# A change to a kernel

A Trainium2 kernel in raw Bass. Each change is traced through the code before it is run; then its result is given, and at the end why.

## The inputs

The reference program's inputs, by name, type and shape:

~~~text
L0_attn_x: float32 [32, 256, 128]
L0_attn_ln_w: float32 [128]
L0_attn_ln_b: float32 [128]
L0_attn_wq: float32 [16, 128, 8]
L0_attn_wk: float32 [16, 128, 8]
L0_attn_wv: float32 [16, 128, 8]
L0_attn_wo: float32 [128, 128]
L0_ffn_W: float32 [128, 128]
L0_ffn_b: float32 [128]
L0_ffn_lora_down: float32 [4, 100]
L0_ffn_lora_up: float32 [50, 4]
L0_ffn_down_aux: float32 [100, 128]
L0_ffn_up_aux: float32 [128, 50]
~~~

## The kernel

This version passes the check below.

~~~python
from contextlib import ExitStack
import concourse.bass as bass
from concourse import mybir
F32 = mybir.dt.float32
BF16 = mybir.dt.bfloat16
ALU = mybir.AluOpType
ACT = mybir.ActivationFunctionType
P = 128
BATCHES, SEQ, D = 32, 256, 128
HEADS = 16
HD = D // HEADS
NB = SEQ // P
PARTS = 3
PART_ROWS = PARTS * HD
SPLIT_ROWS = PARTS * PART_ROWS
SCORE_ROWS = SPLIT_ROWS + PARTS
GROUP = 4
GROUPS = HEADS // GROUP
HALF = HEADS // 2
VW = P // GROUP
PW = SEQ + P
EPS = 1e-5
SCALE = float(HD) ** -0.5
LOWEST = -3.0e38
RING = 3
FIRST, LAST = -3, BATCHES + 2
LOOP_FROM = 4
LOOP_TO = LOOP_FROM + (BATCHES - 4 - LOOP_FROM) // RING * RING
RANK, DDIM, UDIM = 4, 100, 50
class Iteration:
    def __init__(self, eng, base, u, cache):
        self.eng, self.base, self.u, self.cache = eng, base, u, cache
        self.static = isinstance(base, int)
    def runs(self, offset):
        return not self.static or 0 <= self.base + self.u + offset < BATCHES
    def batch(self, offset):
        return self.base + (self.u + offset)
    def ring(self, offset):
        return ((self.base if self.static else LOOP_FROM) + self.u + offset) % RING
    def done(self, offset, per=1):
        c = self.u + offset + 1
        if self.static:
            return max(0, per * (self.base + c))
        if (c, per) not in self.cache:
            self.cache[c, per] = self.eng.snap((self.base + c) * per if per > 1 else self.base + c)
        return self.cache[c, per]
def iterate(eng, step):
    for it in range(FIRST, LOOP_FROM):
        step(Iteration(eng, it, 0, {}))
    with eng.Fori(LOOP_FROM, LOOP_TO - RING + 1, RING) as base:
        cache = {}
        for u in range(RING):
            step(Iteration(eng, base, u, cache))
    for it in range(LOOP_TO, LAST + 1):
        step(Iteration(eng, it, 0, {}))
def build(nc, x, ln_w, ln_b, wq, wk, wv, wo, w_t, bias, down_t, up_t, down_aux, up_aux_t, out):
    with ExitStack() as ctx:
        def sb(name, shape, dt=F32):
            return ctx.enter_context(nc.sbuf_tensor(name, shape, dt))
        def sem(name):
            return ctx.enter_context(nc.semaphore(name))
        def sems(name, n):
            return [sem(f"{name}{i}") for i in range(n)]
        max_bank = [ctx.enter_context(nc.psum_tensor(f"max_bank{i}", [P, 512], F32)) for i in range(2)]
        score_bank = [ctx.enter_context(nc.psum_tensor(f"score_bank{i}", [P, 512], F32)) for i in range(2)]
        pv_bank = [ctx.enter_context(nc.psum_tensor(f"pv_bank{i}", [P, 512], F32)) for i in range(2)]
        bank6 = ctx.enter_context(nc.psum_tensor("bank6", [P, 512], F32))
        bank7 = ctx.enter_context(nc.psum_tensor("bank7", [P, 512], F32))
        ident = sb("ident", [P, P])
        ident_b = sb("ident_b", [P, P], BF16)
        causal = sb("causal", [P, SEQ])
        ones_row = sb("ones_row", [1, P])
        wq_s, wk_s, wv_s, wo_s = (sb(n, [P, D]) for n in ("wq_s", "wk_s", "wv_s", "wo_s"))
        wf_s = sb("wf_s", [P, D])
        w_raw = sb("w_raw", [P, D])
        lnw_s, lnb_s = sb("lnw_s", [P, 1]), sb("lnb_s", [P, 1])
        bias_row = sb("bias_row", [1, D])
        bias_s = sb("bias_s", [P, D])
        down_s, up_s = sb("down_s", [DDIM, RANK]), sb("up_s", [RANK, UDIM])
        daux_s, uaux_s = sb("daux_s", [DDIM, D]), sb("uaux_s", [UDIM, D])
        low1, low2 = sb("low1", [RANK, D]), sb("low2", [UDIM, D])
        xa = sb("xa", [P, NB, D])
        power = sb("power", [P, NB])
        st1, mv1, ve1, rs1 = sb("st1", [P, NB, 6]), sb("mv1", [P, NB, 2]), sb("ve1", [P, NB]), sb("rs1", [P, NB])
        xhat = sb("xhat", [P, NB, D])
        yT = sb("yT", [P, SEQ])
        parts = sb("parts", [P, PARTS, 2, SEQ], BF16)
        rest = sb("rest", [P, 2, SEQ])
        v_ext = [sb(f"v_ext{i}", [P, NB, HEADS, VW]) for i in range(RING)]
        qx = [sb(f"qx{i}", [P, HEADS, SEQ], BF16) for i in range(RING)]
        kx = [sb(f"kx{i}", [P, HEADS, SEQ], BF16) for i in range(RING)]
        rowmax = [sb(f"rowmax{i}", [P, NB, HALF]) for i in range(2)]
        mpart = [sb(f"mpart{i}", [P, NB, PARTS, HALF], BF16) for i in range(2)]
        mrest = [sb(f"mrest{i}", [P, NB, HALF]) for i in range(2)]
        mT = [sb(f"mT{i}", [PARTS * HALF, SEQ], BF16) for i in range(2)]
        probs = sb("probs", [P, HEADS, 2 * SEQ])
        pv_s = [sb(f"pv_s{i}", [P, SEQ]) for i in range(2)]
        rden = sb("rden", [P, NB, GROUP])
        attn = sb("attn", [P, NB, D])
        attnT = sb("attnT", [P, SEQ])
        xr = sb("xr", [P, NB, D])
        z = sb("z", [P, NB, D])
        st2, mv2, ve2, rs2 = sb("st2", [P, NB, 6]), sb("mv2", [P, NB, 2]), sb("ve2", [P, NB]), sb("rs2", [P, NB])
        nm2 = sb("nm2", [P, NB])
        x1 = sb("x1", [P, NB, D])
        x1b = sb("x1b", [P, NB, D])
        x1T = sb("x1T", [P, SEQ])
        f = sb("f", [P, NB, D])
        st3, mv3, ve3, rs3 = sb("st3", [P, NB, 6]), sb("mv3", [P, NB, 2]), sb("ve3", [P, NB]), sb("rs3", [P, NB])
        y = sb("y", [P, NB, D])
        q_rows = nc.dram_tensor("q_rows", [PARTS, P, SEQ], BF16).ap()
        k_rows = nc.dram_tensor("k_rows", [2 * PARTS - 1, P, SEQ], BF16).ap()
        s_w = sem("weights_loaded")
        s_const = sem("constants_made")
        s_const2 = sem("buffers_filled")
        s_low = sem("low_rank_product")
        s_lowc = sem("low_rank_copied")
        s_xa, s_xr, s_st = sem("xa_loaded"), sem("xr_loaded"), sem("y_stored")
        s_ve1, s_ve2, s_ve3 = (sem(f"variance_plus_eps{i}") for i in (1, 2, 3))
        s_stat1, s_mv1, s_rs1, s_xhat = sem("stats1"), sem("mean_var1"), sem("rstd1"), sem("xhat_ready")
        s_xT, s_yT = sem("xT_in_bank6"), sem("yT_ready")
        s_qk, s_p1, s_rest, s_p2, s_p3 = (sem("qk_in_bank6"), sem("parts1_ready"), sem("rest_ready"),
                                          sem("parts2_ready"), sem("parts3_ready"))
        s_stored = sem("parts_stored")
        s_expand = sems("heads_expanded_half", 2)
        s_v, s_vx = sem("v_in_bank6"), sem("v_ext_ready")
        s_mscore, s_mread = sems("max_scores_in_bank_h", HEADS), sems("row_max_of_h", HEADS)
        s_mp1, s_mr, s_mp2, s_mp3 = (sems(n, 2) for n in ("max_part1_", "max_rest_", "max_part2_", "max_part3_"))
        s_mTp, s_mT = sems("maxT_in_bank", 2), sems("maxT_ready", 2)
        s_mrow = sems("max_rows_loaded", 2)
        s_score, s_exp = sems("scores_in_bank_h", HEADS), sems("exp_of_h", HEADS)
        s_mask = sems("probs_masked_group", GROUPS)
        s_pv, s_pvs = sems("pv_in_bank_group", GROUPS), sems("pv_copied_group", GROUPS)
        s_ot, s_rden, s_norm = sems("pvT_in_bank7_group", GROUPS), sems("rden_group", GROUPS), sems("attn_group", GROUPS)
        s_aT, s_aTs = sem("attnT_in_bank7"), sem("attnT_ready")
        s_wo, s_z = sem("out_in_bank7"), sem("z_ready")
        s_stat2, s_mv2, s_rs2, s_nm2, s_x1 = sem("stats2"), sem("mean_var2"), sem("rstd2"), sem("shift2"), sem("x1_ready")
        s_x1b, s_x1T, s_x1Ts = sem("x1_plus_bias"), sem("x1T_in_bank6"), sem("x1T_ready")
        s_ff, s_f = sem("linear_in_bank6"), sem("f_ready")
        s_stat3, s_mv3, s_rs3, s_y = sem("stats3"), sem("mean_var3"), sem("rstd3"), sem("y_ready")
        weights = [(wq_s, wq), (wk_s, wk), (wv_s, wv), (wo_s, wo), (w_raw, w_t), (lnw_s, ln_w), (lnb_s, ln_b),
                   (bias_row, bias), (down_s, down_t), (up_s, up_t), (daux_s, down_aux), (uaux_s, up_aux_t)]
        N_W = 16 * len(weights)
        N_CONST = 7
        EXPAND = 16 * 2 * PARTS
        STORES = 16 * (3 * PARTS - 1)
        MAX_ROWS = 16 * PARTS
        s_passed = {e: sem(f"waits_passed_{e}") for e in ("sp", "pool", "dve")}
        def alone(eng, name):
            eng.sem_inc(s_passed[name], 1)
        block = ctx.enter_context(nc.Block())
        def rows(dram, batch):
            return dram[bass.ds(batch, 1), :, :].rearrange("o (n p) d -> p (o n) d", p=P)
        @block.sync
        def _(sp):
            sp.dma_start(xa[:, :, :], rows(x, 0)).then_inc(s_xa, 16)
            for tile, dram in weights:
                sp.dma_start(tile[:, :], dram[:, :]).then_inc(s_w, 16)
            sp.wait_ge(s_const2, 1)
            def store_part(it, part):
                for dram, which, at in [(q_rows, 0, part), (k_rows, 1, part)] + [(k_rows, 1, PARTS + part)] * (part < 2):
                    sp.dma_start(dram[at, :, :], parts[:, part, which, :]).then_inc(s_stored, 16)
            def expand(it):
                sp.wait_ge(s_stored, it.done(2, STORES))
                r = it.ring(2)
                for half in range(2):
                    heads = slice(half * HALF, half * HALF + HALF)
                    for turn in range(PARTS):
                        to = slice(turn * PART_ROWS, (turn + 1) * PART_ROWS)
                        for dst, src, first in ((qx, q_rows, 0), (kx, k_rows, turn)):
                            sp.dma_start(dst[r][to, heads, :],
                                         src[first:first + PARTS, :, :].rearrange("i (e h) s -> (i e) h s", e=HD)
                                         [:, heads, :]).then_inc(s_expand[half], 16)
            def max_rows(it, half, offset):
                sp.wait_ge(s_mT[half], it.done(offset))
                for part in range(PARTS):
                    sp.dma_start(qx[it.ring(offset)][SPLIT_ROWS + part:SPLIT_ROWS + part + 1,
                                                     half * HALF:(half + 1) * HALF, :],
                                 mT[half][part * HALF:(part + 1) * HALF, :]).then_inc(s_mrow[half], 16)
            def step(it):
                if it.runs(0):
                    max_rows(it, 1, 0)
                if it.runs(2):
                    for s in s_expand:
                        sp.wait_ge(s, it.done(1, EXPAND))
                        alone(sp, "sp")
                    sp.wait_ge(s_p1, it.done(2))
                    store_part(it, 0)
                if it.runs(-3):
                    sp.wait_ge(s_y, it.done(-3))
                    sp.dma_start(rows(out, it.batch(-3)), y[:, :, :]).then_inc(s_st, 16)
                if it.runs(2):
                    sp.wait_ge(s_p2, it.done(2))
                    store_part(it, 1)
                    sp.wait_ge(s_p3, it.done(2))
                    store_part(it, 2)
                    sp.wait_ge(s_score[HEADS - 1], it.done(-1))
                    alone(sp, "sp")
                    expand(it)
                if it.runs(1):
                    max_rows(it, 0, 1)
                if it.runs(4):
                    sp.wait_ge(s_xhat, it.done(3))
                    sp.dma_start(xa[:, :, :], rows(x, it.batch(4))).then_inc(s_xa, 16)
                if it.runs(0):
                    sp.wait_ge(s_z, it.done(-1))
                    sp.dma_start(xr[:, :, :], rows(x, it.batch(0))).then_inc(s_xr, 16)
            iterate(sp, step)
            sp.wait_ge(s_st, 16 * BATCHES)
        @block.gpsimd
        def _(pool):
            pool.memset(ident[:, :], 0.0).then_inc(s_const, 1)
            pool.memset(ident_b[:, :], 0.0).then_inc(s_const, 1)
            pool.memset(causal[:, :], 0.0).then_inc(s_const, 1)
            pool.memset(power[:, :], -0.5).then_inc(s_const, 1)
            pool.wait_ge(s_const, 4)
            for m in (ident, ident_b):
                pool.affine_select(out=m[:, :], in_=m[:, :], compare_op=ALU.not_equal, fill=1.0,
                                   base=0, pattern=[[-1, P]], channel_multiplier=1).then_inc(s_const, 1)
            pool.affine_select(out=causal[:, P:SEQ], in_=causal[:, P:SEQ], compare_op=ALU.is_ge, fill=LOWEST,
                               base=0, pattern=[[-1, P]], channel_multiplier=1).then_inc(s_const, 1)
            def split_max(it, half, offset):
                pool.wait_ge(s_mread[half * HALF + HALF - 1], it.done(offset))
                pool.wait_ge(s_mTp[half], it.done(offset - 1))
                alone(pool, "pool")
                pool.tensor_copy(mpart[half][:, :, 0, :], rowmax[half][:, :, :]).then_inc(s_mp1[half], 1)
                pool.wait_ge(s_mp1[half], it.done(offset))
                pool.tensor_tensor(mrest[half][:, :, :], rowmax[half][:, :, :], mpart[half][:, :, 0, :],
                                   ALU.subtract).then_inc(s_mr[half], 1)
                pool.wait_ge(s_mr[half], it.done(offset))
                alone(pool, "pool")
                pool.tensor_copy(mpart[half][:, :, 1, :], mrest[half][:, :, :]).then_inc(s_mp2[half], 1)
                pool.wait_ge(s_mp2[half], it.done(offset))
                pool.tensor_tensor(mpart[half][:, :, 2, :], mrest[half][:, :, :], mpart[half][:, :, 1, :],
                                   ALU.subtract).then_inc(s_mp3[half], 1)
            def mask(it, group, offset):
                for h in range(GROUP * group, GROUP * group + GROUP):
                    pool.wait_ge(s_exp[h], it.done(offset))
                alone(pool, "pool")
                t = probs[:, GROUP * group:GROUP * group + GROUP, :].rearrange("p h (c s) -> p (h c) s", s=SEQ)[:, :, 0:P]
                pool.affine_select(out=t, in_=t, compare_op=ALU.is_ge, fill=0.0, base=0,
                                   pattern=[[0, GROUP * NB], [1, P]], channel_multiplier=-1)\
                    .then_inc(s_mask[group], 1)
            def rstd(it, ve, rs, added, signal, offset):
                pool.wait_ge(added, it.done(offset))
                pool.tensor_tensor(rs[:, :], ve[:, :], power[:, :], ALU.pow).then_inc(signal, 1)
            def normalise(it, source, stats, scale, target, ready, offset):
                for n in range(NB):
                    ins = pool.tensor_scalar(target[:, n, :], source[:, n, :], stats[:, n, 0:1], scale[:, n:n + 1],
                                             ALU.subtract, ALU.mult)
                ins.then_inc(ready, 1)
            def step(it):
                if it.runs(0):
                    split_max(it, 1, 0)
                if it.runs(-1):
                    mask(it, GROUPS - 1, -1)
                if it.runs(-2):
                    rstd(it, ve2, rs2, s_ve2, s_rs2, -2)
                if it.runs(-3):
                    rstd(it, ve3, rs3, s_ve3, s_rs3, -3)
                    pool.wait_ge(s_rs3, it.done(-3))
                    pool.wait_ge(s_st, it.done(-4, 16))
                    alone(pool, "pool")
                    normalise(it, f, mv3, rs3, y, s_y, -3)
                if it.runs(0):
                    mask(it, 0, 0)
                if it.runs(2):
                    pool.wait_ge(s_p2, it.done(2))
                    pool.tensor_tensor(parts[:, 2, :, :], rest[:, :, :], parts[:, 1, :, :],
                                       ALU.subtract).then_inc(s_p3, 1)
                if it.runs(-2):
                    pool.wait_ge(s_x1, it.done(-2))
                    pool.wait_ge(s_f, it.done(-3))
                    pool.tensor_tensor(x1b[:, :, :], x1[:, :, :],
                                       bias_s[:, :].rearrange("p (o d) -> p o d", o=1).to_broadcast([P, NB, D]),
                                       ALU.add).then_inc(s_x1b, 1)
                if it.runs(1):
                    split_max(it, 0, 1)
                if it.runs(0):
                    mask(it, 1, 0)
                if it.runs(3):
                    rstd(it, ve1, rs1, s_ve1, s_rs1, 3)
                    pool.wait_ge(s_rs1, it.done(3))
                    pool.wait_ge(s_xT, it.done(2))
                    alone(pool, "pool")
                    normalise(it, xa, mv1, rs1, xhat, s_xhat, 3)
                if it.runs(0):
                    mask(it, 2, 0)
            iterate(pool, step)
        @block.scalar
        def _(act):
            def bank6_and_7(it, h):
                if h == 1 and it.runs(2):
                    act.wait_ge(s_xT, it.done(2))
                    act.wait_ge(s_v, it.done(1))
                    act.activation(yT[:, :], bank6[:, 0:SEQ], ACT.Identity, bias=lnb_s[:, :], scale=lnw_s[:, :])\
                        .then_inc(s_yT, 1)
                if h == 1 and it.runs(-1):
                    copy_pv(it, 2, -1)
                if h == 6 and it.runs(-2):
                    act.wait_ge(s_rs2, it.done(-2))
                    act.wait_ge(s_nm2, it.done(-2))
                    act.wait_ge(s_x1T, it.done(-3))
                    act.wait_ge(s_x1b, it.done(-3))
                    for n in range(NB):
                        ins = act.activation(x1[:, n, :], z[:, n, :], ACT.Identity, bias=nm2[:, n:n + 1],
                                             scale=rs2[:, n:n + 1])
                    ins.then_inc(s_x1, 1)
                if h == 3 and it.runs(2):
                    act.wait_ge(s_qk, it.done(2))
                    act.wait_ge(s_stored, it.done(1, STORES))
                    act.activation(parts[:, 0, :, :], bank6[:, :].rearrange("p (a s) -> p a s", a=2), ACT.Copy)\
                        .then_inc(s_p1, 1)
                if h == 4 and it.runs(0):
                    copy_maxT(it, 1, 0, bank7)
                if h == 5 and it.runs(-1):
                    copy_pv(it, 3, -1)
                if h == 5 and it.runs(2):
                    act.wait_ge(s_rest, it.done(2))
                    act.activation(parts[:, 1, :, :], rest[:, :, :], ACT.Copy).then_inc(s_p2, 1)
                if h == 6 and it.runs(2):
                    act.wait_ge(s_v, it.done(2))
                    act.wait_ge(s_pv[GROUPS - 1], it.done(-1))
                    act.wait_ge(s_const2, 1)
                    act.activation(v_ext[it.ring(2)][:, :, :, 0:HD],
                                   bank6[:, 0:SEQ].rearrange("p (n h e) -> p n h e", n=NB, h=HEADS), ACT.Copy)\
                        .then_inc(s_vx, 1)
                if h == 9 and it.runs(-2):
                    act.wait_ge(s_x1T, it.done(-2))
                    act.wait_ge(s_ff, it.done(-3))
                    act.activation(x1T[:, :], bank6[:, 0:SEQ], ACT.Copy).then_inc(s_x1Ts, 1)
                if h == 9 and it.runs(0):
                    copy_pv(it, 0, 0)
                if h == 10 and it.runs(-1):
                    act.wait_ge(s_aT, it.done(-1))
                    act.wait_ge(s_wo, it.done(-2))
                    act.activation(attnT[:, :], bank7[:, 0:SEQ], ACT.Copy).then_inc(s_aTs, 1)
                if h == 12 and it.runs(1):
                    copy_maxT(it, 0, 1, bank6)
                if h == 13 and it.runs(0):
                    copy_pv(it, 1, 0)
            def copy_pv(it, group, offset):
                act.wait_ge(s_pv[group], it.done(offset))
                act.wait_ge(s_ot[(group + 2) % GROUPS], it.done(offset if group >= 2 else offset - 1))
                act.activation(pv_s[group % 2][:, :], pv_bank[group % 2][:, 0:SEQ], ACT.Copy)\
                    .then_inc(s_pvs[group], 1)
            def copy_maxT(it, half, offset, bank):
                act.wait_ge(s_mTp[half], it.done(offset))
                act.wait_ge(s_mrow[half], it.done(offset - 1, MAX_ROWS))
                act.activation(mT[half][:, :], bank[:, :].bitcast(BF16)[0:PARTS * HALF, 0:SEQ], ACT.Copy)\
                    .then_inc(s_mT[half], 1)
            def step(it):
                for h in range(HEADS):
                    if it.runs(0):
                        act.wait_ge(s_score[h], it.done(0))
                        act.wait_ge(s_pv[h // GROUP], it.done(-1))
                        act.activation(probs[:, h, 0:PW], score_bank[h % 2][:, 0:PW], ACT.Exp, scale=SCALE)\
                            .then_inc(s_exp[h], 1)
                    bank6_and_7(it, h)
            act.wait_ge(s_w, N_W)
            iterate(act, step)
        @block.vector
        def _(dve):
            for t in v_ext:
                dve.memset(t[:, :, :, :], 0.0)
            for t in kx:
                dve.memset(t[64:96, :, :], -1.0)
            ins = dve.memset(ones_row[:, :], 1.0)
            ins.then_inc(s_lowc, 1)
            dve.wait_ge(s_lowc, 1)
            for t in v_ext:
                ins = dve.memset(t[:, :, :, HD:HD + 1], 1.0)
            ins.then_inc(s_const2, 1)
            dve.wait_ge(s_low, 1)
            dve.tensor_copy(bias_s[:, :], bank6[:, 0:D])
            dve.tensor_copy(low1[:, :], bank7[0:RANK, 0:D]).then_inc(s_lowc, 1)
            dve.wait_ge(s_low, 2)
            dve.tensor_copy(low2[:, :], bank7[0:UDIM, 0:D]).then_inc(s_lowc, 1)
            dve.wait_ge(s_low, 3)
            dve.tensor_tensor(wf_s[:, :], bank7[:, 0:D], w_raw[:, :], ALU.add).then_inc(s_lowc, 1)
            dve.wait_ge(s_const, N_CONST)
            def stats(source, st, signal):
                for n in range(NB):
                    ins = dve.bn_stats(st[:, n, :], source[:, n, :])
                ins.then_inc(signal, 1)
            def aggregate(st, mv, signal):
                for n in range(NB):
                    ins = dve.bn_aggr(mv[:, n, :], st[:, n, :])
                ins.then_inc(signal, 1)
            def add_eps(mv, ve, signal):
                dve.tensor_scalar(ve[:, :], mv[:, :, 1:2].rearrange("p n o -> p (n o)"), EPS, None, ALU.add)\
                    .then_inc(signal, 1)
            def pvT():
                return bank7[:, 0:SEQ].rearrange("p (n g w) -> p n g w", n=NB, g=GROUP)
            def reciprocal(it, group, offset):
                dve.wait_ge(s_ot[group], it.done(offset))
                dve.reciprocal(rden[:, :, :], pvT()[:, :, :, HD]).then_inc(s_rden[group], 1)
            def divide(it, group, offset):
                dve.wait_ge(s_rden[group], it.done(offset))
                if group == 0:
                    dve.wait_ge(s_aT, it.done(offset - 1))
                o = attn[:, :, group * GROUP * HD:(group + 1) * GROUP * HD].rearrange("p n (g e) -> p n g e", g=GROUP)
                dve.tensor_tensor(o, pvT()[:, :, :, 0:HD],
                                  rden[:, :, :].rearrange("p n (g o) -> p n g o", o=1).to_broadcast([P, NB, GROUP, HD]),
                                  ALU.mult).then_inc(s_norm[group], 1)
            NORMS = {6: (2, -1), 8: (3, -1), 12: (0, 0), 0: (1, -1)}
            def side(it, h):
                if h == 0 and it.runs(-2):
                    dve.wait_ge(s_stat2, it.done(-2))
                    alone(dve, "dve")
                    aggregate(st2, mv2, s_mv2)
                if h == 1 and it.runs(-3):
                    dve.wait_ge(s_mv3, it.done(-3))
                    add_eps(mv3, ve3, s_ve3)
                if h == 1 and it.runs(-2):
                    dve.wait_ge(s_mv2, it.done(-2))
                    add_eps(mv2, ve2, s_ve2)
                if h == 4 and it.runs(-2):
                    dve.wait_ge(s_rs2, it.done(-2))
                    dve.scalar_tensor_tensor(out=nm2[:, :], in0=mv2[:, :, 0:1].rearrange("p n o -> p (n o)"), scalar=-1.0,
                                             in1=rs2[:, :], op0=ALU.mult, op1=ALU.mult).then_inc(s_nm2, 1)
                if h == 4 and it.runs(2):
                    dve.wait_ge(s_p1, it.done(2))
                    dve.wait_ge(s_p3, it.done(1))
                    dve.tensor_tensor(rest[:, :, :], bank6[:, :].rearrange("p (a s) -> p a s", a=2),
                                      parts[:, 0, :, :], ALU.subtract).then_inc(s_rest, 1)
                if h == 8 and it.runs(3):
                    dve.wait_ge(s_xa, it.done(3, 16))
                    stats(xa, st1, s_stat1)
                if h == 9 and it.runs(3):
                    dve.wait_ge(s_stat1, it.done(3))
                    alone(dve, "dve")
                    aggregate(st1, mv1, s_mv1)
                if h == 10 and it.runs(3):
                    dve.wait_ge(s_mv1, it.done(3))
                    add_eps(mv1, ve1, s_ve1)
                if h == 14 and it.runs(-2):
                    dve.wait_ge(s_ff, it.done(-2))
                    dve.wait_ge(s_x1b, it.done(-2))
                    dve.wait_ge(s_y, it.done(-3))
                    dve.tensor_tensor(f[:, :, :], bank6[:, 0:SEQ].rearrange("p (n d) -> p n d", n=NB), x1b[:, :, :],
                                      ALU.add).then_inc(s_f, 1)
                if h == 15 and it.runs(-2):
                    dve.wait_ge(s_f, it.done(-2))
                    stats(f, st3, s_stat3)
                if h == 14 and it.runs(-1):
                    dve.wait_ge(s_wo, it.done(-1))
                    dve.wait_ge(s_xr, it.done(-1, 16))
                    dve.wait_ge(s_x1, it.done(-2))
                    dve.scalar_tensor_tensor(out=z[:, :, :], in0=xr[:, :, :], scalar=2.0,
                                             in1=bank7[:, 0:SEQ].rearrange("p (n d) -> p n d", n=NB),
                                             op0=ALU.mult, op1=ALU.add).then_inc(s_z, 1)
                if h == 0 and it.runs(-3):
                    dve.wait_ge(s_stat3, it.done(-3))
                    alone(dve, "dve")
                    aggregate(st3, mv3, s_mv3)
                if h == 15 and it.runs(-1):
                    dve.wait_ge(s_z, it.done(-1))
                    stats(z, st2, s_stat2)
            def step(it):
                for h in range(HEADS):
                    group, offset = NORMS.get(h, (None, 0))
                    if group is not None and it.runs(offset):
                        reciprocal(it, group, offset)
                    if it.runs(1):
                        half, c = h // HALF, h % HALF
                        dve.wait_ge(s_mscore[h], it.done(1))
                        if c == 0:
                            dve.wait_ge(s_mp3[half], it.done(0))
                        alone(dve, "dve")
                        for n, (a, b) in enumerate(((0, P), (P, PW))):
                            ins = dve.tensor_tensor_reduce(max_bank[h % 2][:, a:b], max_bank[h % 2][:, a:b],
                                                           causal[:, SEQ - (b - a):SEQ], 1.0, LOWEST, ALU.add, ALU.max,
                                                           rowmax[half][:, n, c:c + 1])
                        ins.then_inc(s_mread[h], 1)
                    if group is not None and it.runs(offset):
                        divide(it, group, offset)
                    side(it, h)
            iterate(dve, step)
        @block.tensor
        def _(pe):
            pe.wait_ge(s_w, N_W)
            pe.wait_ge(s_lowc, 1)
            pe.matmul(bank6[:, 0:D], ones_row[:, :], bias_row[:, :], start=True, stop=True)
            pe.matmul(bank7[0:RANK, 0:D], down_s[:, :], daux_s[:, :], start=True, stop=True).then_inc(s_low, 1)
            pe.wait_ge(s_lowc, 2)
            pe.matmul(bank7[0:UDIM, 0:D], up_s[:, :], low1[:, :], start=True, stop=True).then_inc(s_low, 1)
            pe.wait_ge(s_lowc, 3)
            pe.matmul(bank7[:, 0:D], low2[:, :], uaux_s[:, :], start=True, stop=True).then_inc(s_low, 1)
            pe.wait_ge(s_lowc, 4)
            pe.wait_ge(s_const, N_CONST)
            pe.wait_ge(s_const2, 1)
            def max_scores(it, h):
                q, k = qx[it.ring(1)], kx[it.ring(1)]
                if h % HALF == 0:
                    pe.wait_ge(s_expand[h // HALF], it.done(1, EXPAND))
                pe.wait_ge(s_mread[(h - 2) % HEADS], it.done(1 if h >= 2 else 0))
                bank = max_bank[h % 2]
                pe.matmul(bank[:, 0:P], q[0:SPLIT_ROWS, h, 0:P], k[0:SPLIT_ROWS, h, 0:P], start=True, stop=True)
                pe.matmul(bank[:, P:PW], q[0:SPLIT_ROWS, h, P:SEQ], k[0:SPLIT_ROWS, h, 0:SEQ],
                          start=True, stop=True).then_inc(s_mscore[h], 1)
            def scores(it, h):
                q, k = qx[it.ring(0)], kx[it.ring(0)]
                if h % HALF == 0:
                    pe.wait_ge(s_mrow[h // HALF], it.done(0, MAX_ROWS))
                pe.wait_ge(s_exp[(h - 2) % HEADS], it.done(0 if h >= 2 else -1))
                bank = score_bank[h % 2]
                pe.matmul(bank[:, 0:SEQ], k[0:SCORE_ROWS, h, 0:P], q[0:SCORE_ROWS, h, :], start=True, stop=True)
                pe.matmul(bank[:, SEQ:PW], k[0:SCORE_ROWS, h, P:SEQ], q[0:SCORE_ROWS, h, P:SEQ],
                          start=True, stop=True).then_inc(s_score[h], 1)
            def pv(it, group, offset, n):
                r = it.ring(offset)
                if n == 0:
                    pe.wait_ge(s_mask[group], it.done(offset))
                    pe.wait_ge(s_pvs[(group + 2) % GROUPS], it.done(offset if group >= 2 else offset - 1))
                    if group == 0:
                        pe.wait_ge(s_vx, it.done(offset))
                for g in range(GROUP):
                    h = GROUP * group + g
                    bank = pv_bank[group % 2][VW * g:VW * g + VW, :]
                    ins = pe.matmul(bank[:, n * P:SEQ], v_ext[r][:, n, h, :],
                                    probs[:, h, 0:SEQ] if n == 0 else probs[:, h, SEQ:PW],
                                    start=(n == 0), stop=(n == NB - 1), skip_group_check=True)
                if n == NB - 1:
                    ins.then_inc(s_pv[group], 1)
            def transpose2(bank, source, signal):
                for n in range(NB):
                    ins = pe.transpose(bank[:, n * P:n * P + P], source(n), ident[:, :])
                ins.then_inc(signal, 1)
            def pv_transpose(it, group, offset):
                pe.wait_ge(s_pvs[group], it.done(offset))
                transpose2(bank7, lambda n: pv_s[group % 2][:, n * P:n * P + P], s_ot[group])
            def max_transpose(it, half, offset, bank):
                pe.wait_ge(s_mp3[half], it.done(offset))
                for n in range(NB):
                    ins = pe.transpose(bank[:, :].bitcast(BF16)[0:PARTS * HALF, n * P:n * P + P],
                                       mpart[half][:, n, :, :].rearrange("p a h -> p (a h)"), ident_b[:, :])
                ins.then_inc(s_mTp[half], 1)
            def in_bank6(it, h):
                if h == 0 and it.runs(2):
                    pe.wait_ge(s_f, it.done(-3))
                    pe.wait_ge(s_mT[0], it.done(0))
                    pe.wait_ge(s_vx, it.done(1))
                    pe.wait_ge(s_xhat, it.done(2))
                    transpose2(bank6, lambda n: xhat[:, n, :], s_xT)
                if h == 2 and it.runs(2):
                    pe.wait_ge(s_yT, it.done(2))
                    pe.matmul(bank6[:, 0:SEQ], wq_s[:, :], yT[:, :], start=True, stop=True)
                    pe.matmul(bank6[:, SEQ:2 * SEQ], wk_s[:, :], yT[:, :], start=True, stop=True).then_inc(s_qk, 1)
                if h == 5 and it.runs(2):
                    pe.wait_ge(s_rest, it.done(2))
                    for n in range(NB):
                        ins = pe.matmul(bank6[:, n * D:n * D + D], yT[:, n * P:n * P + P], wv_s[:, :],
                                        start=True, stop=True)
                    ins.then_inc(s_v, 1)
                if h == 8 and it.runs(-2):
                    if it.runs(2):
                        pe.wait_ge(s_vx, it.done(2))
                    else:
                        pe.wait_ge(s_mT[0], min(it.done(0), BATCHES))
                        pe.wait_ge(s_vx, BATCHES)
                        pe.wait_ge(s_f, it.done(-3))
                    pe.wait_ge(s_x1, it.done(-2))
                    transpose2(bank6, lambda n: x1[:, n, :], s_x1T)
                if h == 11 and it.runs(1):
                    pe.wait_ge(s_vx, it.done(2) if it.runs(2) else BATCHES)
                    pe.wait_ge(s_x1Ts, it.done(-2))
                    max_transpose(it, 0, 1, bank6)
                if h == 13 and it.runs(-2):
                    pe.wait_ge(s_mT[0], it.done(1) if it.runs(1) else BATCHES)
                    pe.wait_ge(s_x1Ts, it.done(-2))
                    for n in range(NB):
                        ins = pe.matmul(bank6[:, n * D:n * D + D], x1T[:, n * P:n * P + P], wf_s[:, :],
                                        start=True, stop=True)
                    ins.then_inc(s_ff, 1)
            def in_bank7(it, h):
                if h == 3 and it.runs(0):
                    pe.wait_ge(s_norm[1], it.done(-1))
                    max_transpose(it, 1, 0, bank7)
                if h == 5 and it.runs(-1):
                    pe.wait_ge(s_norm[1], it.done(-1))
                    pe.wait_ge(s_mT[1], it.done(0) if it.runs(0) else BATCHES)
                    pv_transpose(it, 2, -1)
                if h == 7 and it.runs(-1):
                    pe.wait_ge(s_norm[2], it.done(-1))
                    pv_transpose(it, 3, -1)
                if h == 9 and it.runs(-1):
                    pe.wait_ge(s_norm[3], it.done(-1))
                    transpose2(bank7, lambda n: attn[:, n, :], s_aT)
                if h == 11 and it.runs(0):
                    pe.wait_ge(s_mT[1], it.done(0))
                    pe.wait_ge(s_aTs, it.done(-1))
                    pv_transpose(it, 0, 0)
                if h == 13 and it.runs(-1):
                    pe.wait_ge(s_norm[0], it.done(0) if it.runs(0) else BATCHES)
                    pe.wait_ge(s_aTs, it.done(-1))
                    for n in range(NB):
                        ins = pe.matmul(bank7[:, n * D:n * D + D], attnT[:, n * P:n * P + P], wo_s[:, :],
                                        start=True, stop=True)
                    ins.then_inc(s_wo, 1)
                if h == 15 and it.runs(0):
                    pe.wait_ge(s_norm[0], it.done(0))
                    pe.wait_ge(s_z, it.done(-1))
                    pv_transpose(it, 1, 0)
            PVS = {3: (3, -1, 0), 4: (3, -1, 1), 7: (0, 0, 0), 8: (0, 0, 1), 11: (1, 0, 0), 12: (1, 0, 1),
                   15: (2, 0, 0), 0: (2, -1, 1)}
            def step(it):
                for h in range(HEADS):
                    if it.runs(1):
                        max_scores(it, h)
                    if it.runs(0):
                        scores(it, h)
                    if h in PVS:
                        group, offset, n = PVS[h]
                        if it.runs(offset):
                            pv(it, group, offset, n)
                    in_bank6(it, h)
                    in_bank7(it, h)
            iterate(pe, step)
def kernel(**inputs):
    import numpy as np
    import concourse.bacc as bacc
    from concourse.bass_utils import run_bass_kernel_spmd
    def of(name):
        return np.asarray(inputs[name])
    def heads_inner(w):
        return w.transpose(1, 2, 0).reshape(D, D)
    arrays = {
        "x": of("L0_attn_x"),
        "ln_w": of("L0_attn_ln_w").reshape(D, 1),
        "ln_b": of("L0_attn_ln_b").reshape(D, 1),
        "wq": heads_inner(of("L0_attn_wq")),
        "wk": heads_inner(of("L0_attn_wk")),
        "wv": of("L0_attn_wv").transpose(1, 0, 2).reshape(D, D),
        "wo": of("L0_attn_wo"),
        "w_t": of("L0_ffn_W").T,
        "bias": of("L0_ffn_b").reshape(1, D),
        "down_t": of("L0_ffn_lora_down").T,
        "up_t": of("L0_ffn_lora_up").T,
        "down_aux": of("L0_ffn_down_aux"),
        "up_aux_t": of("L0_ffn_up_aux").T,
    }
    arrays = {f"in_{k}": np.ascontiguousarray(a) for k, a in arrays.items()}
    nc = bacc.Bacc("TRN2", target_bir_lowering=False, num_devices=1)
    args = [nc.dram_tensor(k, a.shape, mybir.dt.from_np(a.dtype), kind="ExternalInput").ap() for k, a in arrays.items()]
    out = nc.dram_tensor("out", (BATCHES, SEQ, D), F32, kind="ExternalOutput").ap()
    build(nc, *args, out)
    r = run_bass_kernel_spmd(nc, [arrays], core_ids=[0])
    return r.results[0]["out"]
~~~

## The check

Each version is built for the chip and then run in the instruction-level simulator with its race detector on. The run must end, and the outputs must be finite and agree with the reference within bounds. A version can fail by a data race, a semaphore race, a deadlock, NaN or inf, wrong values, a read of memory that it has not written, or a refusal by the build. The simulator fills memory that was never written with NaN and refuses most reads of bytes that still belong to an earlier tile. The race detector takes semaphore waits and drains, with what follows from them, as order. Queue order serves between TensorE's matmuls and transposes, except in the row-tile case below; on another engine it does not order a compute instruction's write after an earlier compute instruction's read, whatever the distance. It also counts as data races, when nothing orders them, two engines on one PSUM bank and 32-partition quadrant, reads included; two matmuls from different row tiles of one tiling mode into one bank and quadrant; and two Pool instructions in which different Q7 cores both read or both write the same 16 partitions, the cores being counted from each operand's start partition. A wait on an engine's compute instruction covers its earlier compute instructions. Most reads of SBUF or PSUM bytes last written under another tensor's name are refused, padding included.

## Change 1, to the kernel above

~~~diff
--- before.py
+++ after.py
@@ -13,7 +13,8 @@
 PARTS = 3
 PART_ROWS = PARTS * HD
 SPLIT_ROWS = PARTS * PART_ROWS
-SCORE_ROWS = SPLIT_ROWS + PARTS
+MAX_PARTS = 2
+SCORE_ROWS = SPLIT_ROWS + MAX_PARTS
 GROUP = 4
 GROUPS = HEADS // GROUP
 HALF = HEADS // 2
@@ -79,6 +80,7 @@
         down_s, up_s = sb("down_s", [DDIM, RANK]), sb("up_s", [RANK, UDIM])
         daux_s, uaux_s = sb("daux_s", [DDIM, D]), sb("uaux_s", [UDIM, D])
         low1, low2 = sb("low1", [RANK, D]), sb("low2", [UDIM, D])
+        zero_rows = sb("zero_rows", [MAX_PARTS * HEADS, SEQ], BF16)
         xa = sb("xa", [P, NB, D])
         power = sb("power", [P, NB])
         st1, mv1, ve1, rs1 = sb("st1", [P, NB, 6]), sb("mv1", [P, NB, 2]), sb("ve1", [P, NB]), sb("rs1", [P, NB])
@@ -90,9 +92,8 @@
         qx = [sb(f"qx{i}", [P, HEADS, SEQ], BF16) for i in range(RING)]
         kx = [sb(f"kx{i}", [P, HEADS, SEQ], BF16) for i in range(RING)]
         rowmax = [sb(f"rowmax{i}", [P, NB, HALF]) for i in range(2)]
-        mpart = [sb(f"mpart{i}", [P, NB, PARTS, HALF], BF16) for i in range(2)]
-        mrest = [sb(f"mrest{i}", [P, NB, HALF]) for i in range(2)]
-        mT = [sb(f"mT{i}", [PARTS * HALF, SEQ], BF16) for i in range(2)]
+        mpart = [sb(f"mpart{i}", [P, NB, MAX_PARTS, HALF], BF16) for i in range(2)]
+        mT = [sb(f"mT{i}", [MAX_PARTS * HALF, SEQ], BF16) for i in range(2)]
         probs = sb("probs", [P, HEADS, 2 * SEQ])
         pv_s = [sb(f"pv_s{i}", [P, SEQ]) for i in range(2)]
         rden = sb("rden", [P, NB, GROUP])
@@ -108,10 +109,11 @@
         f = sb("f", [P, NB, D])
         st3, mv3, ve3, rs3 = sb("st3", [P, NB, 6]), sb("mv3", [P, NB, 2]), sb("ve3", [P, NB]), sb("rs3", [P, NB])
         y = sb("y", [P, NB, D])
-        q_rows = nc.dram_tensor("q_rows", [PARTS, P, SEQ], BF16).ap()
-        k_rows = nc.dram_tensor("k_rows", [2 * PARTS - 1, P, SEQ], BF16).ap()
+        q_rows = nc.dram_tensor("q_rows", [(PART_ROWS + MAX_PARTS) * HEADS, SEQ], BF16).ap()
+        k_rows = nc.dram_tensor("k_rows", [(2 * PARTS - 1) * P, SEQ], BF16).ap()
         s_w = sem("weights_loaded")
         s_const = sem("constants_made")
+        s_zero = sem("zero_rows_made_and_stored")
         s_const2 = sem("buffers_filled")
         s_low = sem("low_rank_product")
         s_lowc = sem("low_rank_copied")
@@ -122,10 +124,10 @@
         s_qk, s_p1, s_rest, s_p2, s_p3 = (sem("qk_in_bank6"), sem("parts1_ready"), sem("rest_ready"),
                                           sem("parts2_ready"), sem("parts3_ready"))
         s_stored = sem("parts_stored")
-        s_expand = sems("heads_expanded_half", 2)
+        s_expand = sem("heads_expanded")
         s_v, s_vx = sem("v_in_bank6"), sem("v_ext_ready")
         s_mscore, s_mread = sems("max_scores_in_bank_h", HEADS), sems("row_max_of_h", HEADS)
-        s_mp1, s_mr, s_mp2, s_mp3 = (sems(n, 2) for n in ("max_part1_", "max_rest_", "max_part2_", "max_part3_"))
+        s_mp1, s_mp2 = sems("max_part1_", 2), sems("max_part2_", 2)
         s_mTp, s_mT = sems("maxT_in_bank", 2), sems("maxT_ready", 2)
         s_mrow = sems("max_rows_loaded", 2)
         s_score, s_exp = sems("scores_in_bank_h", HEADS), sems("exp_of_h", HEADS)
@@ -143,8 +145,8 @@
         N_W = 16 * len(weights)
         N_CONST = 7
         EXPAND = 16 * 2 * PARTS
-        STORES = 16 * (3 * PARTS - 1)
-        MAX_ROWS = 16 * PARTS
+        STORES = 16 * 3
+        MAX_ROWS = 16 * MAX_PARTS
         s_passed = {e: sem(f"waits_passed_{e}") for e in ("sp", "pool", "dve")}
         def alone(eng, name):
             eng.sem_inc(s_passed[name], 1)
@@ -156,46 +158,42 @@
             sp.dma_start(xa[:, :, :], rows(x, 0)).then_inc(s_xa, 16)
             for tile, dram in weights:
                 sp.dma_start(tile[:, :], dram[:, :]).then_inc(s_w, 16)
-            sp.wait_ge(s_const2, 1)
-            def store_part(it, part):
-                for dram, which, at in [(q_rows, 0, part), (k_rows, 1, part)] + [(k_rows, 1, PARTS + part)] * (part < 2):
-                    sp.dma_start(dram[at, :, :], parts[:, part, which, :]).then_inc(s_stored, 16)
+            sp.wait_ge(s_zero, 1)
+            sp.dma_start(q_rows[PARTS * P:, :], zero_rows[:, :]).then_inc(s_zero, 16)
+            sp.wait_ge(s_zero, 17)
+            sp.wait_ge(s_const2, 2)
+            def store_parts(it):
+                for dram, which, first, n in ((q_rows, 0, 0, PARTS), (k_rows, 1, 0, PARTS), (k_rows, 1, PARTS, PARTS - 1)):
+                    sp.dma_start(dram[first * P:(first + n) * P, :].rearrange("(i p) s -> p i s", p=P),
+                                 parts[:, 0:n, which, :]).then_inc(s_stored, 16)
             def expand(it):
-                sp.wait_ge(s_stored, it.done(2, STORES))
                 r = it.ring(2)
-                for half in range(2):
-                    heads = slice(half * HALF, half * HALF + HALF)
-                    for turn in range(PARTS):
-                        to = slice(turn * PART_ROWS, (turn + 1) * PART_ROWS)
-                        for dst, src, first in ((qx, q_rows, 0), (kx, k_rows, turn)):
-                            sp.dma_start(dst[r][to, heads, :],
-                                         src[first:first + PARTS, :, :].rearrange("i (e h) s -> (i e) h s", e=HD)
-                                         [:, heads, :]).then_inc(s_expand[half], 16)
+                q, k = (t.rearrange("(r h) s -> r h s", h=HEADS) for t in (q_rows, k_rows))
+                for turn in range(PARTS):
+                    a, n = turn * PART_ROWS, PART_ROWS + (MAX_PARTS if turn == PARTS - 1 else 0)
+                    sp.dma_start(qx[r][a:a + n, :, :], q[0:n, :, :]).then_inc(s_expand, 16)
+                    sp.dma_start(kx[r][a:a + PART_ROWS, :, :],
+                                 k[turn * HD:turn * HD + PART_ROWS, :, :]).then_inc(s_expand, 16)
             def max_rows(it, half, offset):
                 sp.wait_ge(s_mT[half], it.done(offset))
-                for part in range(PARTS):
+                for part in range(MAX_PARTS):
                     sp.dma_start(qx[it.ring(offset)][SPLIT_ROWS + part:SPLIT_ROWS + part + 1,
                                                      half * HALF:(half + 1) * HALF, :],
                                  mT[half][part * HALF:(part + 1) * HALF, :]).then_inc(s_mrow[half], 16)
             def step(it):
                 if it.runs(0):
                     max_rows(it, 1, 0)
-                if it.runs(2):
-                    for s in s_expand:
-                        sp.wait_ge(s, it.done(1, EXPAND))
-                        alone(sp, "sp")
-                    sp.wait_ge(s_p1, it.done(2))
-                    store_part(it, 0)
                 if it.runs(-3):
                     sp.wait_ge(s_y, it.done(-3))
                     sp.dma_start(rows(out, it.batch(-3)), y[:, :, :]).then_inc(s_st, 16)
                 if it.runs(2):
-                    sp.wait_ge(s_p2, it.done(2))
-                    store_part(it, 1)
+                    sp.wait_ge(s_expand, it.done(1, EXPAND))
+                    alone(sp, "sp")
                     sp.wait_ge(s_p3, it.done(2))
-                    store_part(it, 2)
+                    store_parts(it)
                     sp.wait_ge(s_score[HEADS - 1], it.done(-1))
                     alone(sp, "sp")
+                    sp.wait_ge(s_stored, it.done(2, STORES))
                     expand(it)
                 if it.runs(1):
                     max_rows(it, 0, 1)
@@ -209,6 +207,9 @@
             sp.wait_ge(s_st, 16 * BATCHES)
         @block.gpsimd
         def _(pool):
+            for t in kx:
+                ins = pool.memset(t[:, :, :], -1.0)
+            ins.then_inc(s_const2, 1)
             pool.memset(ident[:, :], 0.0).then_inc(s_const, 1)
             pool.memset(ident_b[:, :], 0.0).then_inc(s_const, 1)
             pool.memset(causal[:, :], 0.0).then_inc(s_const, 1)
@@ -225,14 +226,8 @@
                 alone(pool, "pool")
                 pool.tensor_copy(mpart[half][:, :, 0, :], rowmax[half][:, :, :]).then_inc(s_mp1[half], 1)
                 pool.wait_ge(s_mp1[half], it.done(offset))
-                pool.tensor_tensor(mrest[half][:, :, :], rowmax[half][:, :, :], mpart[half][:, :, 0, :],
-                                   ALU.subtract).then_inc(s_mr[half], 1)
-                pool.wait_ge(s_mr[half], it.done(offset))
-                alone(pool, "pool")
-                pool.tensor_copy(mpart[half][:, :, 1, :], mrest[half][:, :, :]).then_inc(s_mp2[half], 1)
-                pool.wait_ge(s_mp2[half], it.done(offset))
-                pool.tensor_tensor(mpart[half][:, :, 2, :], mrest[half][:, :, :], mpart[half][:, :, 1, :],
-                                   ALU.subtract).then_inc(s_mp3[half], 1)
+                pool.tensor_tensor(mpart[half][:, :, 1, :], rowmax[half][:, :, :], mpart[half][:, :, 0, :],
+                                   ALU.subtract).then_inc(s_mp2[half], 1)
             def mask(it, group, offset):
                 for h in range(GROUP * group, GROUP * group + GROUP):
                     pool.wait_ge(s_exp[h], it.done(offset))
@@ -321,7 +316,7 @@
                 if h == 6 and it.runs(2):
                     act.wait_ge(s_v, it.done(2))
                     act.wait_ge(s_pv[GROUPS - 1], it.done(-1))
-                    act.wait_ge(s_const2, 1)
+                    act.wait_ge(s_const2, 2)
                     act.activation(v_ext[it.ring(2)][:, :, :, 0:HD],
                                    bank6[:, 0:SEQ].rearrange("p (n h e) -> p n h e", n=NB, h=HEADS), ACT.Copy)\
                         .then_inc(s_vx, 1)
@@ -347,7 +342,7 @@
             def copy_maxT(it, half, offset, bank):
                 act.wait_ge(s_mTp[half], it.done(offset))
                 act.wait_ge(s_mrow[half], it.done(offset - 1, MAX_ROWS))
-                act.activation(mT[half][:, :], bank[:, :].bitcast(BF16)[0:PARTS * HALF, 0:SEQ], ACT.Copy)\
+                act.activation(mT[half][:, :], bank[:, :].bitcast(BF16)[0:MAX_PARTS * HALF, 0:SEQ], ACT.Copy)\
                     .then_inc(s_mT[half], 1)
             def step(it):
                 for h in range(HEADS):
@@ -361,10 +356,11 @@
             iterate(act, step)
         @block.vector
         def _(dve):
+            dve.memset(zero_rows[:, :], 0.0).then_inc(s_zero, 1)
+            for t in qx:
+                dve.memset(t[64:P, :, :].bitcast(F32), 0.0)
             for t in v_ext:
                 dve.memset(t[:, :, :, :], 0.0)
-            for t in kx:
-                dve.memset(t[64:96, :, :], -1.0)
             ins = dve.memset(ones_row[:, :], 1.0)
             ins.then_inc(s_lowc, 1)
             dve.wait_ge(s_lowc, 1)
@@ -466,7 +462,7 @@
                         half, c = h // HALF, h % HALF
                         dve.wait_ge(s_mscore[h], it.done(1))
                         if c == 0:
-                            dve.wait_ge(s_mp3[half], it.done(0))
+                            dve.wait_ge(s_mp2[half], it.done(0))
                         alone(dve, "dve")
                         for n, (a, b) in enumerate(((0, P), (P, PW))):
                             ins = dve.tensor_tensor_reduce(max_bank[h % 2][:, a:b], max_bank[h % 2][:, a:b],
@@ -489,15 +485,15 @@
             pe.matmul(bank7[:, 0:D], low2[:, :], uaux_s[:, :], start=True, stop=True).then_inc(s_low, 1)
             pe.wait_ge(s_lowc, 4)
             pe.wait_ge(s_const, N_CONST)
-            pe.wait_ge(s_const2, 1)
+            pe.wait_ge(s_const2, 2)
             def max_scores(it, h):
                 q, k = qx[it.ring(1)], kx[it.ring(1)]
-                if h % HALF == 0:
-                    pe.wait_ge(s_expand[h // HALF], it.done(1, EXPAND))
+                if h == 0:
+                    pe.wait_ge(s_expand, it.done(1, EXPAND))
                 pe.wait_ge(s_mread[(h - 2) % HEADS], it.done(1 if h >= 2 else 0))
                 bank = max_bank[h % 2]
-                pe.matmul(bank[:, 0:P], q[0:SPLIT_ROWS, h, 0:P], k[0:SPLIT_ROWS, h, 0:P], start=True, stop=True)
-                pe.matmul(bank[:, P:PW], q[0:SPLIT_ROWS, h, P:SEQ], k[0:SPLIT_ROWS, h, 0:SEQ],
+                pe.matmul(bank[:, 0:P], q[:, h, 0:P], k[:, h, 0:P], start=True, stop=True)
+                pe.matmul(bank[:, P:PW], q[:, h, P:SEQ], k[:, h, 0:SEQ],
                           start=True, stop=True).then_inc(s_mscore[h], 1)
             def scores(it, h):
                 q, k = qx[it.ring(0)], kx[it.ring(0)]
@@ -505,8 +501,8 @@
                     pe.wait_ge(s_mrow[h // HALF], it.done(0, MAX_ROWS))
                 pe.wait_ge(s_exp[(h - 2) % HEADS], it.done(0 if h >= 2 else -1))
                 bank = score_bank[h % 2]
-                pe.matmul(bank[:, 0:SEQ], k[0:SCORE_ROWS, h, 0:P], q[0:SCORE_ROWS, h, :], start=True, stop=True)
-                pe.matmul(bank[:, SEQ:PW], k[0:SCORE_ROWS, h, P:SEQ], q[0:SCORE_ROWS, h, P:SEQ],
+                pe.matmul(bank[:, 0:SEQ], k[:, h, 0:P], q[:, h, :], start=True, stop=True)
+                pe.matmul(bank[:, SEQ:PW], k[:, h, P:SEQ], q[:, h, P:SEQ],
                           start=True, stop=True).then_inc(s_score[h], 1)
             def pv(it, group, offset, n):
                 r = it.ring(offset)
@@ -531,9 +527,9 @@
                 pe.wait_ge(s_pvs[group], it.done(offset))
                 transpose2(bank7, lambda n: pv_s[group % 2][:, n * P:n * P + P], s_ot[group])
             def max_transpose(it, half, offset, bank):
-                pe.wait_ge(s_mp3[half], it.done(offset))
+                pe.wait_ge(s_mp2[half], it.done(offset))
                 for n in range(NB):
-                    ins = pe.transpose(bank[:, :].bitcast(BF16)[0:PARTS * HALF, n * P:n * P + P],
+                    ins = pe.transpose(bank[:, :].bitcast(BF16)[0:MAX_PARTS * HALF, n * P:n * P + P],
                                        mpart[half][:, n, :, :].rearrange("p a h -> p (a h)"), ident_b[:, :])
                 ins.then_inc(s_mTp[half], 1)
             def in_bank6(it, h):
~~~

### Trace

1. The diff in order.
   - Constants: `MAX_PARTS = 2`, so `SCORE_ROWS` = 74. `SPLIT_ROWS` stays 72 and `PART_ROWS` 24.
   - `zero_rows` is new, [32, 256] BF16. `mpart` shrinks to two parts, `mrest` goes, `mT` becomes [16, 256].
   - `q_rows` becomes [416, 256] and `k_rows` [640, 256].
   - Semaphores: `s_zero` is new, `s_expand` becomes one, `s_mr` and `s_mp3` go. `STORES` = 48, `MAX_ROWS` = 32, `EXPAND` stays 96.
   - SP: stores of parts merge and move after `s_p3`; expand moves all heads at once and adds two zero rows on its last turn; `max_rows` moves two rows.
   - Pool: fills all of `kx` with -1; `split_max` loses two instructions.
   - ACT and DVE: `s_const2` is waited to 2, `copy_maxT` covers 16 partitions, `qx[64:128]` and `zero_rows` are cleared, and the rowmax guard is `s_mp2`.
   - PE: score matmuls contract over 128 rows, one expand wait at h = 0, 16-row transposes.

2. DRAM indices. `q_rows[PARTS * P:, :]` is rows 384 to 415, 32 rows, which matches `zero_rows`. `(r h)` with h = 16 gives q 26 rows and k 40. On turn 2, a = 48 and n = 26, so `qx[r][48:74]` takes q[0:26], and q rows 24 and 25 are the zero rows. k takes rows 16 to 39, the last legal row. Turn t pairs q parts 0, 1, 2 with k parts t, t+1, t+2 of the list k0, k1, k2, k0, k1. The store of `n = PARTS - 1` fills the last two. All nine products are still present.

3. Who writes each byte of the 128-row operands? For q: rows 0 to 73 by expand, rows 74 to 127 by `dve.memset(t[64:P, :, :].bitcast(F32), 0.0)`. The innermost 256 BF16 elements become 128 words, start partition 64, SBUF, a legal VectorE write under the same tensor name. For k: rows 0 to 71 by expand over the Pool fill, rows 72 to 127 from `pool.memset(t[:, :, :], -1.0)`. PE waits `s_const2` to 2 before any score, and SP waits the same before any expand. Nothing unwritten is read.

4. Can the value 2 of `s_const2` be met by one engine? DVE increments once, after the last `v_ext` memset, and Pool once, on its third `kx` memset. Both are required, and the wait covers earlier instructions of each engine, the `qx` clears included. The Pool memsets all start at partition 0, so the cores own the same partitions each time. That closes the overwrites by expand.

5. `s_zero` mixes a compute increment of 1 with a DMA increment of 16. DVE makes it 1; SP waits 1 and then issues the DMA; `sp.wait_ge(s_zero, 17)` needs 1 + 16. No partial count reaches 17, and the DMA cannot start before the first wait passes, so neither wait has an alternative increment. The Trainium skill (DMA: Bandwidth & Descriptors) advises a dedicated semaphore that is 0 at first DMA use, and multiples of 16. This use departs from that advice. It says nothing of a refusal, and the arithmetic is exact; a small risk remains here.

6. Are q rows 72 and 73 zero when maxima are taken? For batch 0, expand in iteration -2 writes zeros into slot 0. In iteration -1 max_scores reads them after `s_expand` reaches 96. `max_rows(it, 0, 1)` later writes heads 0 to 7, following `s_mT[0]`, which follows `s_mTp[0]`, `s_mp2[0]`, `s_mp1[0]` and `s_mread[7]`, hence all reads of those heads. Heads 8 to 15 are other bytes of the row and are written only after `s_mread[15]`. Batch 3 reuses slot 0: expand in iteration 1 first waits `s_score[15]` for batch 0. PE has waited `s_mrow[0]` and `s_mrow[1]` by then, so the new zero write is ordered after the old max rows as well as after the score reads. At the end, batch 31 is expanded in iteration 29 after score 15 of batch 28, the same slot. Closed, on every trip.

7. Values. In the maximum pass q rows 72 to 127 are zero and k rows there are -1, so they add exactly 0. In the score pass rows 72 and 73 add minus the two max parts, and the rest add 0. Dropping the third part leaves a shift error common to every key of one query; the denominator column of `v_ext` carries the same factor, so division cancels it. The residue is some 2^-16 of the maximum or less, so exp stays bounded unless scores are huge.

8. Stores and parts. SP waits only `s_p3`. Pool's third part waits `s_p2`, and ACT issues part 1 before part 2, so all three parts are covered by that wait. The DMA source is [128, n, 256] and the destination `(i p) s -> p i s` has the same shape. Three DMAs of 16 give 48. Next-batch part 0 waits `s_stored` at `it.done(1, STORES)`: for it = -1 that is 48 × 1, all of batch 0. Parts 1 and 2 follow part 0 through `s_rest` and `s_p2`. Overwriting DRAM waits `s_expand` at 96 per batch: 3 turns × 2. Reading it waits `s_stored` in full before expand. No race.

9. Could two batches' increments on `s_expand` blur a wait? The next expand is issued only after SP has seen the previous 96, and stores and their completion lie between. `s_mrow` counts 2 × 16 = 32; ACT waits the preceding batch before overwriting `mT`, and PE waits the current one. These counts agree.

10. Removed Pool instructions. `mpart[:, :, 1, :]` is fp32 rowmax minus part 0, after `s_mp1`, written as BF16. `mpart` reuse waits `s_mTp`. DVE overwrites `rowmax` after `s_mp2`, which follows both reads. PE transposes after `s_mp2`, which covers `s_mp1` too. No use of `s_mp3` or `s_mr` remains on this path; `s_p3` is a different name.

11. Transposes: `mpart[half][:, n, :, :]` gives [128, 16] contiguous; output partitions 0 to 15, pairs on 4-byte boundaries at columns 0 and 128, even lengths. `mT` [16, 256] matches. `mT[half][part * HALF:...]`, 8 partitions of 256, fills one row of 8 heads.

12. Deadlock? SP now waits `s_y` before storing part 0. Pool makes `s_y` of it-3 before it reaches p3, from stats of earlier iterations, without needing the new parts stored. ACT's part 1 of batch it+2 needs only the stores of it+1, done in the previous SP step. Expand needs score 15 of it-1, already required. At start, DVE's `zero_rows` and Pool's `kx` fill wait on nothing. PE's first `s_lowc` wait needs only DVE memsets. No cycle.

13. The added SBUF is 512 bytes against 192 removed, so space is not at issue. PE score matmuls now use all rows from partition 0, one row tile per bank, in the same banks and with the same `s_mread` and `s_exp` waits before a bank is reused; max reads on DVE keep `s_mscore` and `s_mread`.

14. Ranking: no certain fault and no possible race was found. The riskiest new access is expand's write of qx rows 72 and 73, shared with `max_rows`; `sp.wait_ge(s_score[HEADS - 1], it.done(-1))` closes it. The residual doubt is the mixed `s_zero`. The forecast is that the version passes.

Verdict before the run: it passes the check (chance of passing: 87 in 100).

### Result

The version passed the check.

## Why change 1 passed

A near version failed with a data race:

~~~text
RaceCondition: Serialization hazard (Pool instruction with Q7 core 0 writing SBUF partitions 64-79 then Pool instruction with Q7 core 4 writing SBUF partitions 64-79): the earlier instruction is Pool instruction #7 and engine Pool is only synchronized with Pool instructions through #4 when the current instruction issues; two Q7 cores both reading, or both writing, the same 16 SBUF partitions at the same time can corrupt data and hang the Pool engine (seen on trn2 hardware). Make the Pool engine wait for the earlier instruction's completion before it issues the current one.
Earlier instruction:
[cut]
~~~

From that version to this one:

~~~diff
--- before.py
+++ after.py
@@ -189,7 +189,9 @@
                 if it.runs(2):
                     sp.wait_ge(s_expand, it.done(1, EXPAND))
+                    alone(sp, "sp")
                     sp.wait_ge(s_p3, it.done(2))
                     store_parts(it)
                     sp.wait_ge(s_score[HEADS - 1], it.done(-1))
+                    alone(sp, "sp")
                     sp.wait_ge(s_stored, it.done(2, STORES))
                     expand(it)
@@ -207,5 +209,5 @@
         def _(pool):
             for t in kx:
-                ins = pool.memset(t[64:P, :, :], -1.0)
+                ins = pool.memset(t[:, :, :], -1.0)
             ins.then_inc(s_const2, 1)
             pool.memset(ident[:, :], 0.0).then_inc(s_const, 1)
~~~

The place most easily broken is the new Pool fill of `kx`, which stands directly before `pool.memset(ident[:, :], 0.0)` with no Pool wait between. In this version `pool.memset(t[:, :, :], -1.0)` starts at partition 0, as do the `ident`, `ident_b`, `causal` and `power` memsets. Q7 core k therefore writes partitions 16k to 16k+15 in all of them, and no two cores share a block.

The near version had `pool.memset(t[64:P, :, :], -1.0)`. Cores are counted from the operand's start partition, so core 0 wrote 64-79 there, while core 4 writes 64-79 in a memset from partition 0. The message gives exactly that order, core 0 then core 4. The printed part does not name the lines, but only the `kx` memsets start at partition 64, so the earlier instruction is one of them, and the first memset from partition 0 after them is the one of `ident`. Different tensors do not help, because the hazard is per partition block. The first Pool wait, `pool.wait_ge(s_const, 4)`, comes only after four further memsets.

The rule comes from the message, which reports corruption and a hang seen on trn2. The wider fill stays correct because expand overwrites `kx` rows 0 to 71 only after `sp.wait_ge(s_const2, 2)`, and rows 72 to 127 keep -1, against rows of `qx` that are zero except rows 72 and 73, which hold the two max parts in the score pass.

The trace in hindsight. The forecast was right. Step 4 decided it: "The Pool memsets all start at partition 0, so the cores own the same partitions each time." That is the property the near version lacked. Its next words, that this closes the overwrites by expand, join the wrong reason to a true end: the `s_const2` wait of 2 on SP orders expand after the fill. Step 14 ranked expand's rows 72 and 73 as riskiest and passed over the Pool fill.

Recounts hold: `EXPAND` 96, `STORES` 48, `MAX_ROWS` 32, 26 and 40 head rows, 512 bytes against 192. The pass settles step 5's doubt over `s_zero` at 17 for the build and simulator; the chip was not run.

To carry over. When a Pool instruction is added beside others without a wait between, compare the start partitions of their operands and the partitions that they cover: a fill from partition 64 next to one from partition 0 that also covers those partitions puts two Q7 cores on the same 16 partitions, even in different tensors.
